# A change to a kernel

A Trainium2 kernel in raw Bass. Each change is traced through the code before it is run; then its result is given, and at the end why.

## The inputs

From the reference program:

~~~python
kernel_name = 'mk_gps_d2_gnn_r16_e6b60b'
~~~

The reference program's inputs, by name, type and shape:

~~~text
x: float32 [6250, 256]
src: int32 [100000]
dst: int32 [100000]
edge_attr_10: float32 [100000, 10]
edge_attr_4: float32 [100000, 4]
L0_gnn_W1: float32 [256, 1024]
L0_gnn_b1: float32 [1024]
L0_gnn_gamma: float32 [1024]
L0_gnn_beta: float32 [1024]
L0_gnn_W2: float32 [1024, 256]
L0_gnn_b2: float32 [256]
L0_mix_w_norm1: float32 [256]
L0_mix_w_qkv: float32 [256, 768]
L0_mix_w_out: float32 [256, 256]
L0_mix_b_out: float32 [256]
L0_mix_w_norm2: float32 [256]
L0_ffn_router_w1: float32 [256, 128]
L0_ffn_router_b1: float32 [128]
L0_ffn_router_w2: float32 [128, 6]
L0_ffn_router_b2: float32 [6]
L0_ffn_expert_w1: float32 [6, 256, 256]
L0_ffn_expert_b1: float32 [6, 256]
L0_ffn_expert_w2: float32 [6, 256, 256]
L0_ffn_expert_b2: float32 [6, 256]
L0_ffn_expert_w3: float32 [6, 256, 256]
L0_ffn_expert_b3: float32 [6, 256]
L1_gnn_w_00_0: float32 [64, 64]
L1_gnn_w_11_0: float32 [64, 64]
L1_gnn_w_01_1: float32 [64, 64]
L1_gnn_w_10_1: float32 [64, 64]
L1_gnn_fc_w1: float32 [10, 64]
L1_gnn_fc_w2: float32 [64, 1]
L1_mix_Wqkv: float32 [1536, 256]
L1_mix_Wout: float32 [256, 512]
L1_mix_bout: float32 [256]
L1_ffn_Wr: float32 [256, 8]
L1_ffn_br: float32 [8]
L1_ffn_W1: float32 [8, 256, 512]
L1_ffn_b1: float32 [8, 512]
L1_ffn_W2: float32 [8, 512, 256]
L1_ffn_b2: float32 [8, 256]
L1_ffn_gamma: float32 [256]
L1_ffn_beta: float32 [256]
~~~

## The kernel

This version passes the check below. Parts that the changes do not touch are left out, as marked.

~~~python
import math
from contextlib import ExitStack
import concourse.bass as bass
from concourse import mybir
F32 = mybir.dt.float32
I32 = mybir.dt.int32
U32 = mybir.dt.uint32
ALU = mybir.AluOpType
ACT = mybir.ActivationFunctionType
AX = mybir.AxisListType.X
ds = bass.ds
N, D, E = 6250, 256, 100000
P = 128
TN = 125
BN = 2 * TN
NB = N // BN
DC = D // P
WIN = 48
NPAD = N + WIN
CUT = 112
NTILE = -(-E // P)
NG = NTILE // 2
# ... lines 23 to 30 left out
H1, HD1 = 8, 64
# ... lines 32 to 37 stand in the diff
RW = 258
NPADS = NE0 + NJ - -(-2 * N // JOB)
BATCHES = [(b, min(b + 2, NB)) for b in range(0, NB, 2)]
RING = 12
RB = 20
# ... lines 43 to 46 left out
        self.sem, self.names, self.at = sem, names, 0
    def done(self, ins, name):
        assert self.names[self.at % len(self.names)] == name, (self.names, self.at, name)
        self.at += 1
        ins.then_inc(self.sem, 1)
    def wait(self, eng, i, name):
        value = i * len(self.names) + self.names.index(name) + 1
        if not isinstance(value, int) or value > 0:
            eng.wait_ge(self.sem, value)
# ... lines 56 to 58 left out
    def start(self, ins, u):
        ins.then_inc(self.sems[u], 16)
# ... lines 61 to 63 left out
    def wait(self, eng, u, h):
        value = 16 * self.per * (h + 1)
        if not isinstance(value, int) or value > 0:
            eng.wait_ge(self.sems[u], value)
def pipeline(eng, n, stages, unroll=2, loop=True):
    deepest = max(lag for _, lag in stages)
    steps = n + deepest
# ... lines 71 to 89 left out
def gps_kernel(nc, A, out):
    top = ExitStack()
    sem_names = iter(range(10000))
    def sem(name):
        return top.enter_context(nc.semaphore(f"{name}_{next(sem_names)}"))
# ... lines 95 to 97 left out
    class Phase:
# ... lines 99 to 106 left out
        def sb(self, name, shape, dt=F32):
            return self.ctx.enter_context(nc.sbuf_tensor(f"{self.name}_{name}", shape, dt))
# ... lines 109 to 111 left out
        def steps(self, name, *names):
            return Steps(self.sem(name), *names)
        def landing(self, name, slots, per=1):
            return Landing([self.sem(f"{name}{u}") for u in range(slots)], per)
    def sb(name, shape, dt=F32):
        return top.enter_context(nc.sbuf_tensor(name, shape, dt))
# ... lines 118 to 123 left out
    with top:
        ps = top.enter_context(nc.psum_tensor("ps", [P, 8, 512], F32))
        ident = sb("ident", [P, P])
        ones = sb("ones", [P, P])
        iota = sb("iota", [P, P])
        idx = sb("idx", [P, RR * ST], I32)
        wts = sb("wts", [P, RR * ST, 4])
        neg_half = sb("neg_half", [P, 16])
# ... lines 132 to 145 left out
        rel = tables.enter_context(nc.sbuf_tensor("rel_all", [P, NG, 2], F32))
        left = tables.enter_context(nc.sbuf_tensor("left_all", [P, NG, 2], F32))
# ... lines 148 to 154 left out
        x2_d = scratch("x2_d", (N, D))
        xm_d = scratch("xm_d", (N, D))
        xmT_d = scratch("xmT_d", (NB, P, DC * BN))
        x3_d = scratch("x3_d", (N, D))
        f3T_d = scratch("f3T_d", (2 * NB, P, DC * TN))
        f3_d = scratch("f3_d", (N, D))
# ... lines 161 to 188 left out
        def timeline(n_steps, *plans):
            starts = [({s: i for i, s in enumerate(when)}, stages) for when, stages in plans]
            for s in range(n_steps):
                for at, stages in starts:
                    for fn, lag in stages:
                        if s - lag in at:
                            fn(at[s - lag])
        def every(first, period, n):
            return [first + period * i for i in range(n)]
        def tile_of(dram, i):
            return dram[ds(i * TN, TN), :]
# ... lines 200 to 203 left out
        NT, full = 2 * NB, 96
        MEETS = [(int(reach(k * P, -1)) // TN, min(int(reach(min(k * P + P, E) - 1, 1)), N - 1) // TN)
                 for k in range(NTILE)]
# ... lines 207 to 212 stand in the diff
            dst = dstf[:, 0:NTILE].rearrange("p (g j) -> p g j", j=2)
            lo_t = ph.sb("lo_t", [P, NTILE])
            hi_t = ph.sb("hi_t", [P, NTILE])
# ... lines 216 to 221 stand in the diff
            xn = ph.sb("xn", [TN, NT, D])
            st = ph.sb("st", [TN, NT, 6])
            mv = ph.sb("mv", [TN, NT, 2])
            pre = ph.sb("pre", [TN, 2, NT])
            rs = ph.sb("rs", [TN, 2, NT])
            shift = ph.sb("shift", [TN, NT])
            s_in, s_f, s_t, s_c, s_b, s_x, s_g, s_tab, s_fill = (ph.sem(n) for n in
                                                                 ("in", "f", "t", "c", "b", "x", "g", "tab", "fill"))
            LB = 5
            x_in = ph.landing("xin", NB, 2)
            xn_out = ph.sem("xn_out")
            pres = ph.steps("pres", "pre")
            root = ph.steps("root", "root")
            shifted = ph.steps("shifted", "shift")
            normed = ph.steps("normed", "t0", "t1")
            with nc.Block() as block:
# ... lines 238 to 269 left out
                def _(e):
# ... lines 271 to 274 left out
                    for tab, side in ((lo_t, 0), (hi_t, 1)):
                        k = 0
                        while k < NTILE:
                            run = next((q for q in range(k, NTILE) if MEETS[q][side] != MEETS[k][side]), NTILE)
# ... lines 279 to 284 stand in the diff
                        root.done(e.tensor_tensor(rs[:, :, at], pre[:, :, at],
                                                  neg_half[0:TN, 0:1].unsqueeze(1).broadcast_to([TN, 2, 2 * LB]),
# ... lines 287 to 302 left out
                def _(e):
                    box = [0]
                    s_v = ph.sem("v")
                    def step(ins):
                        chained(e, ins, s_v, box)
                    def row_stats(b):
                        for i in range(LB * b, LB * (b + 1)):
                            x_in.wait(e, i, 0)
                            for t in range(2):
                                ins = e.bn_stats(st[:, 2 * i + t, :], xin[:, 2 * i + t, :])
                        step(ins)
                        for k in range(2 * LB * b, 2 * LB * (b + 1)):
                            ins = e.bn_aggr(mv[:, k, :], st[:, k, :])
# ... lines 316 to 328 left out
                    for k in range(2):
                        e.tensor_copy(raw_f[:, k, :], raw_i[:, k, :]).then_inc(s_f, 1)
# ... lines 331 to 339 left out
                    shifts(0)
# ... lines 341 to 347 stand in the diff
                    shifts(2)
# ... lines 349 to 356 left out
                    step(e.tensor_scalar(turns[:, 0, :], base[0:1, :], float(RING1), float(RING1), ALU.is_ge, ALU.mult))
                    step(e.tensor_scalar(turns[:, 1, :], base[0:1, :], 2.0 * RING1, float(RING1), ALU.is_ge, ALU.mult))
# ... lines 359 to 366 stand in the diff
                    shifts(3)
                    row_stats(4)
                    step(e.tensor_scalar(ok[:, :, :], ok[:, :, :], -1.0, 1.0, ALU.mult, ALU.add))
                    e.tensor_reduce(bad[:, 1:2], ok[:, :, :].rearrange("p g j -> p (g j)"), AX, ALU.add).then_inc(s_g, 1)
# ... lines 371 to 382 left out
        with Phase("p3f") as ph:
            rows = ph.sb("rows", [TN, NT, D])
# ... lines 385 to 389 left out
            hot = ph.sb("hot", [P, TN])
            s_rows, s_hot, s_sum, s_add = (ph.sem(n) for n in ("rows", "hot", "sum", "add"))
# ... lines 392 to 455 left out
        with Phase("g1") as ph:
            GR, HR, SR, RG, LEAD, AR = 23, 14, 4, 12, 10, 3
            got = ph.sb("got", [P, GR, D])
            hot = ph.sb("hot", [P, HR, WIDE * TN])
# ... lines 460 to 475 left out
            k1 = ph.sb("k1", [TN, 2, D])
            v1 = ph.sb("v1", [TN, 2, DC, P + HD0])
# ... lines 478 to 482 left out
            bout = ph.sb("bout", [TN, D])
# ... lines 484 to 512 left out
            ready = ph.steps("ready", "hot")
# ... lines 514 to 530 left out
            accd = ph.steps("accd", "acc")
# ... lines 532 to 541 left out
            roots = ph.steps("roots", "root")
# ... lines 543 to 549 left out
            QKV = every(2, 12, NB)
            MIX = [QKV[-1] + 20]
            ATT = every(MIX[0] + 6, 9, NT)
            WTS = every(90, 20, ST)
            UPS = []
# ... lines 555 to 742 left out
                        accd.done(e.tensor_tensor(kv_acc[:, :], kv_acc[:, :], ps[:, 3, 0:DC * (P + HD0)], ALU.add), "acc")
# ... lines 744 to 773 left out
                        hsum.done(e.tensor_tensor(xa[:, i % AR, :], xa[:, i % AR, :], bout[:, :], ALU.add), "xb")
# ... lines 775 to 810 left out
                    def step(ins):
                        chained(e, ins, s_v, box)
# ... lines 813 to 953 left out
        class RowNorm:
            def __init__(self, ph, name, writes, tiles=2, bufs=2):
                self.tiles, self.bufs = tiles, bufs
                self.st = ph.sb(f"{name}_st", [TN, bufs, tiles, 6])
                self.mv = ph.sb(f"{name}_mv", [TN, bufs, tiles, 2])
                self.pre = ph.sb(f"{name}_pre", [TN, bufs, tiles])
                self.rs = ph.sb(f"{name}_rs", [TN, bufs, tiles])
                self.stats = ph.steps(f"{name}_stats", *(f"stats{t}" for t in range(tiles)), *(f"aggr{t}" for t in range(tiles)),
                                      "pre")
                self.root = ph.steps(f"{name}_root", "root")
                self.norm = ph.steps(f"{name}_norm", *writes)
                self.last = writes[-1]
            def row_stats(self, e, i, u, x):
                self.norm.wait(e, i - self.bufs, self.last)
                for t in range(self.tiles):
                    self.stats.done(e.bn_stats(self.st[:, u, t, :], x[:, t, :]), f"stats{t}")
                self.stats.wait(e, i, f"stats{self.tiles - 1}")
                e.sem_inc(s_held["DVE"], 1)
                for t in range(self.tiles):
                    self.stats.done(e.bn_aggr(self.mv[:, u, t, :], self.st[:, u, t, :]), f"aggr{t}")
                self.stats.wait(e, i, f"aggr{self.tiles - 1}")
                self.stats.done(e.tensor_scalar(self.pre[:, u, :], self.mv[:, u, :, 1], 1.0, LN_EPS,
                                                ALU.mult, ALU.add), "pre")
            def roots(self, e, i, u):
                self.stats.wait(e, i, "pre")
                self.root.done(e.tensor_tensor(self.rs[:, u, :], self.pre[:, u, :], neg_half[0:TN, 0:self.tiles],
                                               ALU.pow), "root")
            def scaled(self, e, u, t, dst, src):
                return e.tensor_scalar(dst, src, self.mv[:, u, t, 0:1], self.rs[:, u, t:t + 1],
                                       ALU.subtract, ALU.mult)
# ... lines 984 to 1019 left out
            before = ph.sb("before", [TN, TN])
# ... lines 1021 to 1038 left out
            count = ph.sb("count", [P, NE0])
# ... lines 1040 to 1043 left out
            done = ph.sb("done", [P, NJ, NE0])
# ... lines 1045 to 1052 left out
            s_count, s_pad = ph.sem("count"), ph.sem("pad")
# ... lines 1054 to 1057 left out
            sums1 = ph.steps("sums", "b2", "x1")
            ln = RowNorm(ph, "ln", ("f0", "f1"))
            turn = ph.steps("turn", "turn")
            copied = ph.steps("copied", "cols")
# ... lines 1062 to 1220 left out
                    def step(ins):
                        chained(e, ins, s_v, box)
# ... lines 1223 to 1332 left out
        with Phase("p6") as ph:
            WB, XB, YB, ZB = 3, 4, 4, 3
# ... lines 1335 to 1341 left out
            to = ph.sb("to", [P, YB, 2], I32)
            z = wj[0:TN, :, 0:4 * D].rearrange("p r (k t f) -> p r k t f", k=2, t=2)
            acc = ph.sb("acc", [TN, ZB, 2, D])
            xm = ph.sb("xm", [TN, ZB, 2, D])
            xmT = ph.sb("xmT", [P, ZB, DC * BN])
# ... lines 1347 to 1351 left out
            weights = ph.steps("weights", "w")
            ids = ph.steps("ids", "goes", "to")
            turn = ph.steps("turn", "x")
            copied = ph.steps("copied", "x")
            up = [ph.steps(n, "mm") for n in ("a", "b", "c")]
# ... lines 1357 to 1364 left out
            with nc.Block() as block:
# ... lines 1366 to 1476 left out
                def _(e):
# ... lines 1478 to 1489 left out
                        ids.done(e.tensor_tensor(to[:, j % YB, :], goes[:, j % YB, :], xr[:, j % XB, :, D], ALU.add), "to")
# ... lines 1491 to 1511 left out
                    def normed(i, u, h):
                        ln.root.wait(e, i, "root")
                        r = i % ZB
                        mturn.wait(e, i - ZB, "turn")
                        m_out.wait(e, r, i // ZB - 1)
                        for t in range(2):
                            ln.norm.done(ln.scaled(e, u, t, xm[:, r, t, 0:MUL], acc[:, r, t, 0:MUL]), f"s{t}")
                            ln.norm.done(ln.scaled(e, u, t, xm[:, r, t, MUL:D].rearrange("p (m i) -> p i m", m=3),
                                                   acc[:, r, t, MUL:D].rearrange("p (i m) -> p i m", m=3)), f"v{t}")
                    pipeline(e, NB, [(normed, 1), (mix, 0)], loop=False)
# ... lines 1522 to 1539 stand in the diff
        NCH, NV = -(-NTILE // P), P // UU
        def chunk_rows(n):
            left = E - n * P * P
# ... lines 1543 to 1545 left out
        with Phase("p8f") as ph:
            NW = (N + WIN - 1) // WIN
            msg = ph.sb("msg", [P, SL, NW * WIN])
            left = ph.sb("left", [P, NG, 2])
# ... lines 1550 to 1556 stand in the diff
            mt = ph.sb("mt", [P, SL, TN])
            w1b = ph.sb("w1b", [2 * K1, 2, C1])
# ... lines 1559 to 1566 stand in the diff
            s_idx, s_pe, s_dve, s_chain, s_act = (ph.sem(n) for n in ("idx", "go_pe", "go_dve", "chain", "go_act"))
            s_x2, s_mt, s_mm, s_y, s_st, s_go = (ph.sem(n) for n in ("x2", "mt", "mm", "y", "st", "go"))
            s_pad, s_eT, s_ec, s_hid, s_silu, s_w, s_wz = (ph.sem(n) for n in ("pad", "eT", "ec", "hid", "silu", "w", "wz"))
            with nc.Block() as block:
                @block.sync
                def _(e):
                    some = e.value_load(flag0[0:1, 1:2], min_val=0, max_val=E)
                    with e.If(some > 0):
                        e.dma_start(left[:, :, :].rearrange("p g j -> p (g j)"), left_d).then_inc(s_l, 16)
# ... lines 1576 to 1648 left out
                def _(e):
                    some = e.value_load(flag0[0:1, 1:2], min_val=0, max_val=E)
                    wt = wts[:, 0:NTILE, :].rearrange("p (g j) k -> p g j k", j=2)
                    with e.If(some > 0):
                        e.memset(msg[:, :, :], 0.0).then_inc(s_l, 1)
                        e.wait_ge(s_l, 16 * 4 + 1)
                        with e.Fori(0, NG) as g:
# ... lines 1656 to 1666 left out
                            with e.Fori(0, NW) as w:
# ... lines 1668 to 1676 left out
                                weighted(e, hotw, hot, wr, 1).then_inc(s_hot, 1)
                                e.wait_ge(s_sum, w + 1)
                                to = msg[:, :, ds(w * WIN, WIN)]
# ... lines 1680 to 1684 left out
                        with e.Fori(0, NT) as i:
                            e.tensor_copy(mt[:, :, :], msg[:, :, ds(i * TN, TN)]).then_inc(s_mt, 1)
                            e.wait_ge(s_x2, i * 16 + 16)
# ... lines 1688 to 1698 stand in the diff
            emb = ph.sb("emb", [P, P * K1])
# ... lines 1700 to 1702 left out
            hs = ph.sb("hs", [P, 2, UU, C1])
            hwr = ph.sb("hwr", [P, UU, C1])
            rad = ph.sb("rad", [P, P])
            half = ph.sb("half", [P, 22 * D])
# ... lines 1707 to 1709 left out
            v1 = half[0:TN, 14 * D:18 * D].rearrange("p (u n) -> p u n", u=2)
            k1 = half[0:TN, 18 * D:22 * D].rearrange("p (u n) -> p u n", u=2)
# ... lines 1712 to 1714 left out
            rs = ph.sb("rs", [TN, 2, H1])
            acc = ph.sb("acc", [P, IC, P])
            mix1 = ph.sb("mix1", [P, DC, D])
            wq = ph.sb("wq", [P, IC, D])
            wo = ph.sb("wo", [P, IC, D])
# ... lines 1720 to 1729 stand in the diff
            landed = ph.landing("got", GB, 2)
            ready = ph.steps("ready", "hot", "hotw")
# ... lines 1732 to 1739 left out
            scaled = ph.steps("scaled", "wr")
            summed = ph.steps("summed", "sums")
            added = ph.steps("added", "add")
# ... lines 1743 to 1748 left out
            kroot = ph.steps("kroot", "root")
# ... lines 1750 to 1773 stand in the diff
            ZERO = [b if b < RB else P9[b - RB] + 5 for b in range(NT)]
            REACH = [MEETS[2 * g + 1][1] for g in range(NG)]
            for b in range(RB, NT):
# ... lines 1777 to 1783 stand in the diff
            with nc.Block() as block:
                @block.sync
                def _(e):
                    for to, src in ((rel[:, :, :].rearrange("p g j -> p (g j)"), rel_d), (base[:, :], base_d)):
                        e.dma_start(to, src).then_inc(s_in, 16)
                    e.dma_start(wkv[:, :, :], chunked(A["L1_mix_WkvT"])).then_inc(s_w, 16)
                    def load_emb(n):
                        if n:
                            eturn.wait(e, NV * n - 1, "turn")
                        for at, rows, runs in chunk_rows(n):
                            e.dma_start(emb[at:at + rows, 0:runs * K1],
                                        A["edge_attr_10"][(n * P + at) * P:(n * P + at) * P + (rows - 1) * P + runs, :]
                                        .rearrange("(r q) f -> r (q f)", q=runs)).then_inc(e_in, 16)
# ... lines 1797 to 1801 left out
                    def load_kv(i):
# ... lines 1803 to 1806 left out
                    def load_rest(i):
                        e.dma_start(wq[:, :, :], chunked(A["L1_mix_Wq"])).then_inc(s_c, 16)
                        e.dma_start(wo[:, :, :], chunked(A["L1_mix_WoutT"])).then_inc(s_c, 16)
# ... lines 1810 to 1836 stand in the diff
                def _(e):
                    e.memset(w1b[:, :, :], 0.0).then_inc(s_wz, 1)
                    e.memset(emb[:, :], 0.0).then_inc(s_wz, 1)
                    def gather(g):
                        summed.wait(e, g - GB, "sums")
# ... lines 1842 to 1846 left out
                    def mask(i):
                        e.memset(same[:, :], 0.0).then_inc(s_z, 1)
                        e.wait_ge(s_z, 1)
# ... lines 1850 to 1857 stand in the diff
                        rows.wait(e, b - RB, "rows")
                        to = ring[:, :, cols(b)]
                        pads = [ring[:, :, RING1:RING1 + WIN]] if b % RB == 0 else []
                        for part in (*pads, to):
                            ins = e.activation(part, iota[:, 0:1].unsqueeze(2).broadcast_to([P, SL, part.shape[2]]), ACT.Copy)
                        blank.done(ins, "zero")
                    def square(i):
                        sizes.wait(e, i - 1, "sum")
                        dots.wait(e, i - 2, "dots")
# ... lines 1867 to 1871 left out
                    def roots(i):
                        sizes.wait(e, i, "prod")
                        kn.wait(e, i - 2, "k")
# ... lines 1875 to 1891 stand in the diff
                        hidden.wait(e, i - 2, "hid")
                        ecopy.done(e.activation(embT[:, i % 2, :], ps[0:UU * K1, 2, 0:P], ACT.Copy), "embT")
                    def do_silu(i):
                        hidden.wait(e, i, "hid")
                        rads.wait(e, i - 2, "mul")
# ... lines 1897 to 1904 stand in the diff
                    def centre(i):
                        e.wait_ge(s_w, 16)
                        heads = wkv[:, :, :].rearrange("p c (h d) -> p (c h) d", d=HD1)
                        e.tensor_reduce(means[:, :], heads, AX, ALU.add).then_inc(s_p, 1)
                        e.wait_ge(s_p, 2)
                        e.scalar_tensor_tensor(heads, means[:, :].unsqueeze(2).broadcast_to([P, DC * 2 * H1, HD1]),
                                               -1.0 / HD1, heads, ALU.mult, ALU.add).then_inc(s_p, 1)
                    def make_hot(g):
                        if g == 0:
# ... lines 1914 to 1924 stand in the diff
# ... lines 1925 to 1935 left out
                    def scale_weights(n):
                        rturn.wait(e, n, "T")
                        ready1.wait(e, P // 2 * (n - 1) - 1, "hotw")
# ... lines 1939 to 1941 left out
                    def accumulate(g):
                        at = e.value_load(base[0:1, g:g + 1], min_val=0, max_val=RING1 - 1)
                        summed.wait(e, g, "sums")
                        added.wait(e, g - 1, "add")
# ... lines 1946 to 1953 stand in the diff
                        at = (FOLD[i] % RB) * TN
                        to = ring[:, :, at:at + WIN]
                        folded.done(e.tensor_tensor(to, to, ring[:, :, RING1:RING1 + WIN], ALU.add), "pad")
                    def size(i):
                        u = i % 2
                        squares.wait(e, i, "v")
                        kroot.wait(e, i - 2, "root")
# ... lines 1961 to 1965 left out
                    def scale_k(i):
                        u = i % 2
                        kroot.wait(e, i, "root")
# ... lines 1969 to 1971 left out
                        dots.wait(e, i - 2, "dots")
# ... lines 1973 to 1988 stand in the diff
                    def mix_outer(i):
# ... lines 1990 to 2020 stand in the diff
                        landed.wait(e, g % GB, g // GB)
                        ready.wait(e, g, "hotw")
# ... lines 2023 to 2029 stand in the diff
                            e.wait_ge(e_in, 16 * sum(len(chunk_rows(m)) for m in range(n + 1)))
                            scaled.wait(e, n - 1, "wr")
                        ecopy.wait(e, i - 1, "embT")
                        eturn.done(e.transpose(ps[0:UU * K1, 2, 0:P], emb[:, v * UU * K1:(v + 1) * UU * K1], ident[:, :]), "turn")
                    def turn_radial(n):
# ... lines 2035 to 2037 left out
                    def hidden_of(i):
# ... lines 2039 to 2044 left out
                    def project(i):
# ... lines 2046 to 2048 left out
                        for bank, name, at in ((KB[i % 2], "k", 0), (V, "v", INNER)):
                            if name == "k":
                                kn.wait(e, i - 2, "k")
                            else:
                                squares.wait(e, i - 1, "copy")
# ... lines 2054 to 2056 left out
                            proj.done(mm, name)
# ... lines 2058 to 2067 stand in the diff
                        e.wait_ge(s_f, 1)
                        for j in range(IC):
# ... lines 2070 to 2072 left out
                    def mix_wq(i):
                        e.wait_ge(s_f, 2)
                        for c in range(DC):
                            for j in range(IC):
                                mm = e.matmul(ps[:, 3, c * D:(c + 1) * D], wq[:, j, c * P:(c + 1) * P], a1[:, j, :],
                                              start=(j == 0), stop=(j == IC - 1))
                        mm.then_inc(s_m, 1)
# ... lines 2080 to 2090 stand in the diff
                        for k in range(SL):
                            mm = e.matmul(to, ring[:, k, cols(i)], wm[:, k, :], start=False, stop=(k == SL - 1))
                        rows.done(mm, "rows")
                    def turned(i):
# ... lines 2095 to 2105 stand in the diff
            w2 = ph.sb("w2", [P, 2, FC, D])
# ... lines 2107 to 2114 left out
            wr = router.sb("wr", [P, DC, NE1])
# ... lines 2116 to 2175 left out
                    def step(ins):
                        chained(e, ins, s_v, box)
# ... lines 2178 to 2220 left out
            f3T = ph.sb("f3T", [P, 2, 2, DC * TN])
            hid = ph.sb("hid", [P, 2, 2, FC, BN])
            f3 = ph.sb("f3", [TN, 2, 2, D])
            x3 = ph.sb("x3", [TN, 2, 2, D])
# ... lines 2225 to 2231 left out
            sums = ph.steps("sums", "bias", "z")
# ... lines 2233 to 2339 left out
~~~

## The check

Each version is built for the chip and then run in the instruction-level simulator with its race detector on. The run must end, and the outputs must be finite and agree with the reference within bounds. A version can fail by a data race, a semaphore race, a deadlock, NaN or inf, wrong values, a read of memory that it has not written, or a refusal by the build. The simulator fills memory that was never written with NaN and refuses most reads of bytes that still belong to an earlier tile. The race detector takes semaphore waits and drains, with what follows from them, as order. Queue order serves between TensorE's matmuls and transposes, except in the row-tile case below; on another engine it does not order a compute instruction's write after an earlier compute instruction's read, whatever the distance. It also counts as data races, when nothing orders them, two engines on one PSUM bank and 32-partition quadrant, reads included; two matmuls from different row tiles of one tiling mode into one bank and quadrant; and two Pool instructions in which different Q7 cores both read or both write the same 16 partitions, the cores being counted from each operand's start partition. A wait on an engine's compute instruction covers its earlier compute instructions. Most reads of SBUF or PSUM bytes last written under another tensor's name are refused, padding included.

## Change 1, to the kernel above

~~~diff
--- before.py
+++ after.py
@@ -32,6 +32,7 @@
 NE1, F1 = 8, 512
 MUL = 64
 SPREAD = 4.0
+SPAN = 2 * P * N / E * (1 + 4.5 / math.sqrt(2 * P))
 JOB = 2 * P
 CAP = 26 * JOB
 NJ = (2 * N + NE0 * (JOB - 1)) // JOB
@@ -207,6 +208,7 @@
         OPENS = [min(k for k in range(NTILE) if MEETS[k][0] <= b <= MEETS[k][1]) for b in range(NT)]
         CLOSES = [max(k for k in range(NTILE) if MEETS[k][0] <= b <= MEETS[k][1]) for b in range(NT)]
         WIDE = max(hi - lo + 1 for lo, hi in MEETS)
+        WINS = [min(WIN, 4 * math.ceil((2 * SPAN * min((2 * g + 2) * P / E, 1.0) + 3) / 4)) for g in range(NG)]
         with Phase("p0") as ph:
             raw_i = ph.sb("raw_i", [RR, 2, RU], I32)
             raw_f = ph.sb("raw_f", [RR, 2, RU])
@@ -216,6 +218,7 @@
             base = ph.sb("base", [P, NG])
             turns = ph.sb("turns", [1, 2, NG])
             ok = ph.sb("ok", [P, NG, 2])
+            win_t = ph.sb("win_t", [P, NG])
             near = ph.sb("near", [P, NTILE])
             bad = ph.sb("bad", [P, 2])
             xin = ph.sb("xin", [TN, NT, D])
@@ -279,6 +282,10 @@
                             ins = e.memset(tab[:, k:run], float((MEETS[k][side] + side) * TN))
                             k = run
                         ins.then_inc(s_tab, 1)
+                    for w in sorted(set(WINS)):
+                        g, n = WINS.index(w), WINS.count(w)
+                        ins = e.memset(win_t[:, g:g + n], float(w))
+                    ins.then_inc(s_tab, 1)
                     for b in range(NB // LB):
                         pres.wait(e, b, "pre")
                         at = slice(2 * LB * b, 2 * LB * (b + 1))
@@ -341,7 +348,7 @@
                     row_stats(1)
                     shifts(1)
                     row_stats(2)
-                    e.wait_ge(s_tab, 2)
+                    e.wait_ge(s_tab, 3)
                     step(e.tensor_tensor(near[:, :], dstf[:, 0:NTILE], lo_t[:, :], ALU.is_ge))
                     step(e.tensor_tensor(left0[:, :], dstf[:, 0:NTILE], hi_t[:, :], ALU.is_lt))
                     step(e.tensor_tensor(near[:, :], near[:, :], left0[:, :], ALU.mult))
@@ -359,8 +366,8 @@
                     step(e.tensor_tensor(turns[:, 0, :], turns[:, 0, :], turns[:, 1, :], ALU.add))
                     step(e.tensor_tensor(base_i[:, :], base[0:1, :], turns[:, 0, :], ALU.subtract))
                     step(e.tensor_scalar(left[:, :, :], rel[:, :, :], 0.0, None, ALU.is_ge))
-                    step(e.scalar_tensor_tensor(ok[:, :, :], rel[:, :, :], float(WIN), left[:, :, :],
-                                                ALU.is_lt, ALU.mult))
+                    step(e.tensor_tensor(ok[:, :, :], rel[:, :, :], win_t[:, :].unsqueeze(2).broadcast_to([P, NG, 2]), ALU.is_lt))
+                    step(e.tensor_tensor(ok[:, :, :], ok[:, :, :], left[:, :, :], ALU.mult))
                     step(e.tensor_tensor(ok[:, :, :], ok[:, :, :], near[:, :].rearrange("p (g j) -> p g j", j=2), ALU.mult))
                     step(e.scalar_tensor_tensor(rel[:, :, :], rel[:, :, :], 1.0, ok[:, :, :], ALU.add, ALU.mult))
                     step(e.tensor_scalar(rel[:, :, :], rel[:, :, :], -1.0, None, ALU.add))
@@ -1522,18 +1529,18 @@
         layer0.close()
         SL, WK, IC = 7, 4 * WIN, H1 * HD1 // P
         INNER = H1 * HD1
-        def one_hot(e, to, offsets):
-            return e.tensor_tensor(to, iota[:, 0:WIN].unsqueeze(1).broadcast_to([P, 2, WIN]),
-                                   offsets.unsqueeze(2).broadcast_to([P, 2, WIN]), ALU.is_equal)
-        def weighted(e, to, hot, weights, j):
-            return e.tensor_tensor(to[:, j, :, :], hot[:, j, :].unsqueeze(1).broadcast_to([P, 4, WIN]),
-                                   weights[:, j, :].unsqueeze(2).broadcast_to([P, 4, WIN]), ALU.mult)
-        def edge_sums(e, bank, rows, hotw):
+        def one_hot(e, to, offsets, w=WIN):
+            return e.tensor_tensor(to, iota[:, 0:w].unsqueeze(1).broadcast_to([P, 2, w]),
+                                   offsets.unsqueeze(2).broadcast_to([P, 2, w]), ALU.is_equal)
+        def weighted(e, to, hot, weights, j, w=WIN):
+            return e.tensor_tensor(to[:, j, 0:4 * w].rearrange("p (k w) -> p k w", k=4),
+                                   hot[:, j, :].unsqueeze(1).broadcast_to([P, 4, w]),
+                                   weights[:, j, :].unsqueeze(2).broadcast_to([P, 4, w]), ALU.mult)
+        def edge_sums(e, bank, rows, hotw, w=WIN):
             for c in range(DC):
                 for j in range(2):
-                    at, n = (0, WK) if c == 0 else (WK, 3 * WIN)
-                    rhs = hotw[:, j, :, :].rearrange("p k w -> p (k w)")[:, c * WIN:WK]
-                    mm = e.matmul(ps[:, bank, at:at + n], rows[j][:, c * P:(c + 1) * P], rhs,
+                    at, n = (0, 4 * w) if c == 0 else (4 * w, 3 * w)
+                    mm = e.matmul(ps[:, bank, at:at + n], rows[j][:, c * P:(c + 1) * P], hotw[:, j, c * w:4 * w],
                                   start=(j == 0), stop=(j == 1))
             return mm
         UU, K1, C1 = 8, 10, 64
@@ -1550,7 +1557,7 @@
             now = ph.sb("now", [P, 2], I32)
             got = ph.sb("got", [P, 2, D])
             hot = ph.sb("hot", [P, 2, WIN])
-            hotw = ph.sb("hotw", [P, 2, 4, WIN])
+            hotw = ph.sb("hotw", [P, 2, WK])
             start = ph.sb("start", [P, 1])
             off = ph.sb("off", [P, 2])
             x2 = got[0:TN, 0, :]
@@ -1559,8 +1566,8 @@
             w2r = ph.sb("w2r", [P, C1])
             emb = ph.sb("emb", [P, 2, K1])
             embT = ph.sb("embT", [2 * K1, P])
-            hs = hotw[:, 0, :, :].rearrange("p k w -> p (k w)")[:, 0:2 * C1].rearrange("p (j c) -> p j c", j=2)
-            hwr = hotw[:, 1, :, :].rearrange("p k w -> p (k w)")[:, 0:2 * C1].rearrange("p (j c) -> p j c", j=2)
+            hs = hotw[:, 0, 0:2 * C1].rearrange("p (j c) -> p j c", j=2)
+            hwr = hotw[:, 1, 0:2 * C1].rearrange("p (j c) -> p j c", j=2)
             rad = ph.sb("rad", [P, 2])
             wr = ph.sb("wr", [P, 2, 4])
             s_l, s_rows, s_hot, s_sum, s_add = (ph.sem(n) for n in ("l", "rows", "hot", "sum", "add"))
@@ -1688,11 +1695,12 @@
                             e.wait_ge(s_mm, i + 1)
                             e.tensor_tensor(x2, x2, ps[0:TN, 1, 0:D], ALU.add).then_inc(s_y, 1)
         with Phase("g2") as ph:
-            GB, HR, BANKS, LEAD, P9R, FIRST = 13, 7, (0, 1), 4, 5, 22
+            GB, HR, BANKS, LEAD, FIRST = 13, 7, (0, 1), 5, 57
+            XI, XB, XR, FR = 5, 4, 8, 4
             ring = ph.sb("ring", [P, SL, RING1 + WIN])
             got = ph.sb("got", [P, 2 * GB, D])
             hot = ph.sb("hot", [P, HR, 2, WIN])
-            hotw = ph.sb("hotw", [P, HR, 2, 4, WIN])
+            hotw = ph.sb("hotw", [P, HR, 2, WK])
             rel = ph.sb("rel", [P, NG, 2])
             base = ph.sb("base", [1, NG], I32)
             wr = ph.sb("wr", [P, 2, P, 4])
@@ -1720,10 +1728,12 @@
             a1 = ph.sb("a1", [P, IC, D])
             same = ph.sb("same", [P, P])
             bout = ph.sb("bout", [TN, D])
-            xmT = half[:, 0:P9R * D].rearrange("p (u f) -> p u f", u=P9R)[:, :, 0:DC * TN].rearrange("p u (c n) -> p u c n", c=DC)
-            x2, xb, x3 = (half[0:TN, k * P9R * D:(k + 1) * P9R * D].rearrange("p (u f) -> p u f", u=P9R) for k in (1, 2, 3))
-            f3 = ph.sb("f3", [TN, P9R, D])
-            f3T = ph.sb("f3T", [P, P9R, DC, TN])
+            xmT = half[:, 0:XI * D].rearrange("p (u f) -> p u f", u=XI)[:, :, 0:DC * TN].rearrange("p u (c n) -> p u c n", c=DC)
+            x2 = half[0:TN, XI * D:2 * XI * D].rearrange("p (u f) -> p u f", u=XI)
+            xb = half[0:TN, 2 * XI * D:(2 * XI + XB) * D].rearrange("p (u f) -> p u f", u=XB)
+            x3 = half[0:TN, (2 * XI + XB) * D:(2 * XI + XB + XR) * D].rearrange("p (u f) -> p u f", u=XR)
+            f3 = ph.sb("f3", [TN, FR, D])
+            f3T = ph.sb("f3T", [P, FR, DC, TN])
             fsum = ph.sb("fsum", [P, DC, NT])
             s_in, s_w, s_c, s_p, s_z, s_m, s_f, s_o, s_wb, s_w2r, s_wz, s_wd = (
                 ph.sem(n) for n in ("in", "w", "c", "p", "z", "m", "f", "o", "wb", "w2r", "wz", "wd"))
@@ -1750,24 +1760,24 @@
             inverse = ph.steps("inverse", "inv")
             kn = ph.steps("kn", "k")
             dots = ph.steps("dots", "dots")
-            accd = ph.steps("accd", "acc")
-            x_in = ph.landing("xi", P9R, 2)
-            x_out, f_out, t_out = (ph.landing(n, P9R) for n in ("xo", "fo", "to"))
+            x_in = ph.landing("xi", XI, 2)
+            x_out = ph.landing("xo", XR)
+            f_out, t_out = (ph.landing(n, FR) for n in ("fo", "to"))
             rows = ph.steps("rows", "rows")
             biased = ph.steps("biased", "xb")
             sums3 = ph.steps("sums", "x3")
-            ln = RowNorm(ph, "ln", ("f",), tiles=1, bufs=P9R)
+            ln = RowNorm(ph, "ln", ("f",), tiles=1, bufs=XR)
             turn = ph.steps("turn", "turn")
             copied = ph.steps("copied", "c0", "c1")
             GROUPS = every(FIRST, 1, NG)
             UNITS = [(n, v) for n in range(NCH) for v in range(NV)]
-            RAD = [v if n == 0 else FIRST + P // 2 * (n - 1) + 7 * v // 2 for n, v in UNITS]
+            RAD = [3 * v if n == 0 else FIRST + P // 2 * (n - 1) + 13 * v // 4 for n, v in UNITS]
             CHUNKS = [RAD[NV * n + NV - 1] for n in range(NCH)]
             LOADS = [0, *(c + 2 for c in CHUNKS[:-1])]
             for n in range(NCH):
-                assert CHUNKS[n] + 8 <= FIRST + P // 2 * n + 1
+                assert CHUNKS[n] + 12 <= FIRST + P // 2 * n + 1
             KV = every(FIRST + 2, 4, NT)
-            MIX = [KV[-1] + 11]
+            MIX = [KV[-1] + 13]
             P9 = []
             for b in range(NT):
                 P9.append(max(FIRST + CLOSES[b] // 2 + LEAD, P9[-1] + 3 if b else MIX[0] + 3))
@@ -1777,7 +1787,9 @@
                 assert ZERO[b] < FIRST + OPENS[b - 1] // 2 + LEAD + 1, b
             assert sorted(ZERO) == ZERO
             FOLD = [b for b in range(RB, NT, RB)]
-            LAST_STEP = P9[-1] + 20
+            PAIRS = [P9[b] for b in range(1, NT, 2)]
+            F3 = [P9[b | 1] + 14 + b % 2 for b in range(NT)]
+            LAST_STEP = P9[-1] + 24
             def cols(b):
                 return slice((b % RB) * TN, (b % RB) * TN + TN)
             KB, V, DOTS = (3, 4), 5, 6
@@ -1810,27 +1822,27 @@
                         e.dma_start(bout[:, :], A["L1_mix_bout"].partition_broadcast(TN)).then_inc(s_c, 16)
                     def load(i):
                         if i == 0:
-                            accd.wait(e, NT - 1, "acc")
-                        rows.wait(e, i - P9R, "rows")
-                        x_in.start(e.dma_start(xmT[:, i % P9R, :, :],
+                            dots.wait(e, NT - 1, "dots")
+                        rows.wait(e, i - XI, "rows")
+                        x_in.start(e.dma_start(xmT[:, i % XI, :, :],
                                                xmT_d[i // 2].rearrange("p (c t n) -> p c t n", c=DC, t=2)[:, :, i % 2, :]),
-                                   i % P9R)
-                        biased.wait(e, i - P9R, "xb")
-                        x_in.start(e.dma_start(x2[:, i % P9R, :], tile_of(x2_d, i)), i % P9R)
+                                   i % XI)
+                        biased.wait(e, i - XI, "xb")
+                        x_in.start(e.dma_start(x2[:, i % XI, :], tile_of(x2_d, i)), i % XI)
                     def store_x3(i):
                         sums3.wait(e, i, "x3")
-                        x_out.start(e.dma_start(tile_of(x3_d, i), x3[:, i % P9R, :]), i % P9R)
+                        x_out.start(e.dma_start(tile_of(x3_d, i), x3[:, i % XR, :]), i % XR)
                     def store_f3(i):
                         ln.norm.wait(e, i, "f")
-                        f_out.start(e.dma_start(tile_of(f3_d, i), f3[:, i % P9R, :]), i % P9R)
+                        f_out.start(e.dma_start(tile_of(f3_d, i), f3[:, i % FR, :]), i % FR)
                     def store_f3T(i):
                         copied.wait(e, i, "c1")
-                        t_out.start(e.dma_start(f3T_d[i], f3T[:, i % P9R, :, :].rearrange("p c n -> p (c n)")), i % P9R)
-                    timeline(LAST_STEP, (LOADS[1:], [(lambda n: load_emb(n + 1), 0)]), (KV, [(load_kv, 0)]), ([20], [(load_rest, 0)]),
-                             (P9, [(load, 0), (store_x3, 6), (store_f3, 14), (store_f3T, 16)]))
-                    for u in range(P9R):
-                        for s in (x_out, f_out, t_out):
-                            s.wait(e, u, (NT - 1 - u) // P9R)
+                        t_out.start(e.dma_start(f3T_d[i], f3T[:, i % FR, :, :].rearrange("p c n -> p (c n)")), i % FR)
+                    timeline(LAST_STEP, (LOADS[1:], [(lambda n: load_emb(n + 1), 0)]), (KV, [(load_kv, 0)]), ([FIRST], [(load_rest, 0)]),
+                             (P9, [(load, 0), (store_x3, 6)]), (F3, [(store_f3, 1), (store_f3T, 4)]))
+                    for s, n in ((x_out, XR), (f_out, FR), (t_out, FR)):
+                        for u in range(n):
+                            s.wait(e, u, (NT - 1 - u) // n)
                     e.dma_start(fsum_d, fsum[:, :, :].rearrange("p c n -> p (c n)")).then_inc(s_o, 16)
                     e.wait_ge(s_o, 16)
                 @block.gpsimd
@@ -1850,8 +1862,11 @@
                         for q in range(2):
                             qs = slice(q * HD1, (q + 1) * HD1)
                             e.memset(same[qs, qs], 1.0 / N).then_inc(s_z, 1)
-                    timeline(LAST_STEP, (GROUPS, [(gather, 0)]), ([30], [(mask, 0)]),
-                             (P9, [(lambda i: ln.roots(e, i, i % P9R), 12)]))
+                    def roots(i):
+                        ln.stats.wait(e, 2 * i + 1, "pre")
+                        at = slice(2 * i % XR, 2 * i % XR + 2)
+                        ln.root.done(e.tensor_tensor(ln.rs[:, at, 0], ln.pre[:, at, 0], neg_half[0:TN, 0:2], ALU.pow), "root")
+                    timeline(LAST_STEP, (GROUPS, [(gather, 0)]), ([FIRST + 8], [(mask, 0)]), (PAIRS, [(roots, 15)]))
                 @block.scalar
                 def _(e):
                     def zero(b):
@@ -1875,17 +1890,19 @@
                         kroot.done(e.activation(rs[:, i % 2, :], pr[:, i % 2, :], ACT.Sqrt), "root")
                     def copy(i):
                         turn.wait(e, i, "turn")
-                        t_out.wait(e, i % P9R, i // P9R - 1)
+                        t_out.wait(e, i % FR, i // FR - 1)
                         for c in range(DC):
-                            copied.done(e.activation(f3T[:, i % P9R, c, :], ps[:, 5 + i % 2, c * TN:(c + 1) * TN], ACT.Copy,
+                            copied.done(e.activation(f3T[:, i % FR, c, :], ps[:, 5 + i % 2, c * TN:(c + 1) * TN], ACT.Copy,
                                                      accum_out=fsum[:, c, i:i + 1]), f"c{c}")
                     def weigh(g):
                         u, n, k = g % HR, g // (P // 2), 2 * g % P + 1
                         ready.wait(e, g, "hot")
                         scaled.wait(e, n, "wr")
                         summed.wait(e, g - HR, "sums")
+                        w = WINS[g]
                         for m in range(4):
-                            ins = e.activation(hotw[:, u, 1, m, :], hot[:, u, 1, :], ACT.Copy, scale=wr[:, n % 2, k, m:m + 1])
+                            ins = e.activation(hotw[:, u, 1, m * w:(m + 1) * w], hot[:, u, 1, 0:w], ACT.Copy,
+                                               scale=wr[:, n % 2, k, m:m + 1])
                         ready1.done(ins, "hotw")
                     def copy_emb(i):
                         eturn.wait(e, i, "turn")
@@ -1897,8 +1914,8 @@
                         silu.done(e.activation(hs[:, i % 2, :, :],
                                                ps[:, 7, 0:UU * C1].rearrange("p (u c) -> p u c", u=UU),
                                                ACT.Silu, scale=K1 ** -0.5), "silu")
-                    timeline(LAST_STEP, (GROUPS, [(weigh, 2)]), (RAD, [(do_silu, 4), (copy_emb, 2)]), (ZERO, [(zero, 0)]),
-                             (KV, [(square, 4), (roots, 6)]), (P9, [(copy, 15)]))
+                    timeline(LAST_STEP, (GROUPS, [(weigh, 3)]), (RAD, [(do_silu, 7), (copy_emb, 3)]), (ZERO, [(zero, 0)]),
+                             (KV, [(square, 5), (roots, 8)]), (F3, [(copy, 2)]))
                 @block.vector
                 def _(e):
                     e.memset(acc[:, :, :], 0.0).then_inc(s_p, 1)
@@ -1914,11 +1931,12 @@
                             e.wait_ge(s_in, 32)
                         summed.wait(e, g - HR, "sums")
                         u = g % HR
-                        ready.done(one_hot(e, hot[:, u, :, :], rel[:, g, :]), "hot")
+                        w = WINS[g]
+                        ready.done(one_hot(e, hot[:, u, :, 0:w], rel[:, g, :], w), "hot")
                         ready.wait(e, g, "hot")
                         n, k = g // (P // 2), 2 * g % P
                         scaled.wait(e, n, "wr")
-                        ready.done(weighted(e, hotw[:, u, :, :, :], hot[:, u, :, :], wr[:, n % 2, k:k + 2, :], 0), "hotw")
+                        ready.done(weighted(e, hotw[:, u, :, :], hot[:, u, :, 0:w], wr[:, n % 2, k:k + 2, :], 0, w), "hotw")
                     def radial(i):
                         if i == 0:
                             e.wait_ge(s_w2r, 16)
@@ -1946,8 +1964,9 @@
                         reach = min(REACH[g] + 1, NT - 1)
                         if g == 0 or reach > min(REACH[g - 1] + 1, NT - 1):
                             blank.wait(e, reach, "zero")
-                        to = ring[:, :, ds(at, WIN)]
-                        added.done(e.tensor_tensor(to, to, ps[:, BANKS[g % len(BANKS)], 0:SL * WIN].rearrange("p (k n) -> p k n", k=SL),
+                        w = WINS[g]
+                        to = ring[:, :, ds(at, w)]
+                        added.done(e.tensor_tensor(to, to, ps[:, BANKS[g % len(BANKS)], 0:SL * w].rearrange("p (k n) -> p k n", k=SL),
                                                    ALU.add), "add")
                     def fold(i):
                         added.wait(e, CLOSES[FOLD[i]] // 2, "add")
@@ -1973,16 +1992,11 @@
                         kn.done(e.tensor_tensor(k1[:, u, :].rearrange("p (h d) -> p h d", h=H1),
                                                 ps[0:TN, KB[u], :].rearrange("p (h d) -> p h d", h=H1),
                                                 rs[:, u, :].unsqueeze(2).broadcast_to([TN, H1, HD1]), ALU.mult), "k")
-                    def accumulate_kv(i):
-                        dots.wait(e, i, "dots")
-                        accd.wait(e, i - 1, "acc")
-                        flat = acc[:, :, :].rearrange("p j d -> p (j d)")
-                        accd.done(e.tensor_tensor(flat, flat, ps[:, DOTS, :], ALU.add), "acc")
                     def mix_masked(i):
                         e.wait_ge(s_z, 3)
-                        accd.wait(e, NT - 1, "acc")
-                        e.tensor_tensor(acc[:, :, :], acc[:, :, :], same[:, :].unsqueeze(1).broadcast_to([P, IC, P]),
-                                        ALU.mult).then_inc(s_f, 1)
+                        dots.wait(e, NT - 1, "dots")
+                        e.tensor_tensor(acc[:, :, :], ps[:, DOTS, :].rearrange("p (j d) -> p j d", j=IC),
+                                        same[:, :].unsqueeze(1).broadcast_to([P, IC, P]), ALU.mult).then_inc(s_f, 1)
                     def mix_inner(i):
                         e.wait_ge(s_m, 1)
                         e.tensor_copy(a1[:, :, :], ps[:, 5:7, :].rearrange("p b (k n) -> p (b k) n", k=2)).then_inc(s_f, 1)
@@ -1990,31 +2004,29 @@
                         e.wait_ge(s_m, 2)
                         e.tensor_copy(mix1[:, :, :], ps[:, 3, :].rearrange("p (c n) -> p c n", c=DC)).then_inc(s_f, 1)
                     def add_bias(i):
-                        r = i % P9R
                         if i == 0:
                             e.wait_ge(s_c, 48)
-                        x_in.wait(e, r, i // P9R)
-                        sums3.wait(e, i - P9R, "x3")
-                        biased.done(e.tensor_tensor(xb[:, r, :], x2[:, r, :], bout[:, :], ALU.add), "xb")
+                        x_in.wait(e, i % XI, i // XI)
+                        sums3.wait(e, i - XB, "x3")
+                        biased.done(e.tensor_tensor(xb[:, i % XB, :], x2[:, i % XI, :], bout[:, :], ALU.add), "xb")
                     def x3_of(i):
-                        r = i % P9R
+                        r = i % XR
                         rows.wait(e, i, "rows")
                         biased.wait(e, i, "xb")
-                        x_out.wait(e, r, i // P9R - 1)
-                        sums3.done(e.tensor_tensor(x3[:, r, :], ps[0:TN, 3 + i % 2, 0:D], xb[:, r, :], ALU.add), "x3")
+                        x_out.wait(e, r, i // XR - 1)
+                        sums3.done(e.tensor_tensor(x3[:, r, :], ps[0:TN, 3 + i % 2, 0:D], xb[:, i % XB, :], ALU.add), "x3")
                         sums3.wait(e, i, "x3")
                         ln.row_stats(e, i, r, x3[:, r:r + 1, :])
                     def f3_of(i):
-                        r = i % P9R
-                        ln.root.wait(e, i, "root")
-                        turn.wait(e, i - P9R, "turn")
-                        f_out.wait(e, r, i // P9R - 1)
-                        ln.norm.done(ln.scaled(e, r, 0, f3[:, r, :], x3[:, r, :]), "f")
+                        ln.root.wait(e, i // 2, "root")
+                        turn.wait(e, i - FR, "turn")
+                        f_out.wait(e, i % FR, i // FR - 1)
+                        ln.norm.done(ln.scaled(e, i % XR, 0, f3[:, i % FR, :], x3[:, i % XR, :]), "f")
                     timeline(LAST_STEP, (GROUPS, [(accumulate, LEAD + 1)]), ([P9[b] for b in FOLD], [(fold, 3)]),
-                             (RAD, [(radial, 5)]), (CHUNKS, [(scale_weights, 7)]), (GROUPS, [(make_hot, 1)]), ([FIRST], [(centre, 1)]),
-                             (KV, [(accumulate_kv, 9), (scale_k, 7), (size, 5)]),
+                             (RAD, [(radial, 9)]), (CHUNKS, [(scale_weights, 12)]), (GROUPS, [(make_hot, 1)]), ([FIRST], [(centre, 1)]),
+                             (KV, [(scale_k, 9), (size, 6)]),
                              (MIX, [(mix_masked, 0), (mix_inner, 2), (mix_outer, 4)]),
-                             (P9, [(f3_of, 13), (x3_of, 5), (add_bias, 3)]))
+                             (F3, [(f3_of, 0)]), (P9, [(x3_of, 5), (add_bias, 3)]))
                 @block.tensor
                 def _(e):
                     def sums(g):
@@ -2023,7 +2035,7 @@
                         ready1.wait(e, g, "hotw")
                         added.wait(e, g - len(BANKS), "add")
                         summed.done(edge_sums(e, BANKS[g % len(BANKS)], [got[:, 2 * (g % GB) + j, :] for j in range(2)],
-                                              hotw[:, g % HR, :, :, :]), "sums")
+                                              hotw[:, g % HR, :, :], WINS[g]), "sums")
                     def turn_emb(i):
                         n, v = UNITS[i]
                         if v == 0:
@@ -2058,10 +2070,10 @@
                     def products(i):
                         kn.wait(e, i, "k")
                         squares.wait(e, i, "copy")
-                        accd.wait(e, i - 1, "acc")
                         for j in range(IC):
                             js = slice(j * P, (j + 1) * P)
-                            mm = e.matmul(ps[:, DOTS, js], v1[:, i % 2, js], k1[:, i % 2, js], start=True, stop=True)
+                            mm = e.matmul(ps[:, DOTS, js], v1[:, i % 2, js], k1[:, i % 2, js],
+                                          start=(i == 0 and j == 0), stop=(i == NT - 1 and j == IC - 1))
                         dots.done(mm, "dots")
                     def mix_wo(i):
                         e.wait_ge(s_c, 48)
@@ -2080,11 +2092,11 @@
                     def product(i):
                         if i == 0:
                             e.wait_ge(s_f, 3)
-                        x_in.wait(e, i % P9R, i // P9R)
+                        x_in.wait(e, i % XI, i // XI)
                         sums3.wait(e, i - 2, "x3")
                         to = ps[0:TN, 3 + i % 2, 0:D]
                         for c in range(DC):
-                            e.matmul(to, xmT[:, i % P9R, c, :], mix1[:, c, :], start=(c == 0), stop=False)
+                            e.matmul(to, xmT[:, i % XI, c, :], mix1[:, c, :], start=(c == 0), stop=False)
                         added.wait(e, CLOSES[i] // 2, "add")
                         if i in FOLD:
                             folded.wait(e, FOLD.index(i), "pad")
@@ -2095,11 +2107,12 @@
                         ln.norm.wait(e, i, "f")
                         copied.wait(e, i - 2, "c1")
                         for c in range(DC):
-                            mm = e.transpose(ps[:, 5 + i % 2, c * TN:(c + 1) * TN], f3[:, i % P9R, c * P:(c + 1) * P],
+                            mm = e.transpose(ps[:, 5 + i % 2, c * TN:(c + 1) * TN], f3[:, i % FR, c * P:(c + 1) * P],
                                              ident[0:TN, 0:TN])
                         turn.done(mm, "turn")
-                    timeline(LAST_STEP, (GROUPS, [(sums, LEAD)]), (RAD, [(hidden_of, 3), (turn_emb, 1)]), (CHUNKS, [(turn_radial, 6)]),
-                             (KV, [(products, 8), (project, 3)]), (MIX, [(mix_wo, 1), (mix_wq, 3)]), (P9, [(turned, 14), (product, 4)]))
+                    timeline(LAST_STEP, (GROUPS, [(sums, LEAD)]), (RAD, [(hidden_of, 5), (turn_emb, 1)]), (CHUNKS, [(turn_radial, 11)]),
+                             (KV, [(products, 11), (project, 3)]), (MIX, [(mix_wo, 1), (mix_wq, 3)]), (F3, [(turned, 1)]),
+                             (P9, [(product, 4)]))
         with Phase("p11") as ph:
             FC = F1 // P
             w1 = ph.sb("w1", [P, 2, DC, F1])
~~~

### Trace

1. The diff, hunk by hunk.
   - `SPAN` and `WINS` give each group its own window width.
   - p0 adds `win_t`, a third `s_tab` increment, and a split `ok` test.
   - `one_hot`, `weighted` and `edge_sums` take `w`, and `hotw` is flattened to `[P, 2, WK]` (p8f) and `[P, HR, 2, WK]` (g2).
   - g2 replaces `P9R` by `XI=5, XB=4, XR=8, FR=4`, sets `LEAD` 5 and `FIRST` 57, and re-slices `half`.
   - `accd` goes, and `products` accumulates in PSUM bank 6.
   - Roots move to Pool in pairs, `F3` is a new schedule, and many lags change.

2. Widths. SPAN = 2·128·6250/100000·(1+4.5/16) = 20.5. NTILE = 782 and NG = 391. For g=0 the fraction is 0.00256, so (0.105+3)/4 rounds up to 1 and w=4. At g=195 it is about 0.502, giving 23.6/4 and w=24. At the end the fraction is 1, giving 44/4 and w=44. The list never decreases, so `WINS.index(w), WINS.count(w)` are contiguous runs and every column of `win_t` is written. Could an edge past w be lost? `ok` tests `rel < win_t`, so such an edge drops out of `rel`. The complement of `ok` feeds `bad`, and p8f runs on `some > 0` with default width 48. The lines forming the `left` table and flag are partly left out, but they read the same `ok`.

3. p0 order. The Pool memsets of `win_t` end in the third `s_tab` increment. VectorE's `e.wait_ge(s_tab, 3)` precedes the `ok` test, and a wait on the last covers earlier ones. The two new `tensor_tensor` steps go through `step`, which chains. Shapes are `[P, NG, 2]` against a broadcast `[P, NG, 1]`, legal in SBUF. The growth is 1,564 bytes per partition.

4. Edge sums. With w=44, c=0 writes columns 0:176 and c=1 176:308; with w=4 they write 0:16 and 16:28. `accumulate` reads 0:7w, so no unwritten PSUM column is read. The c=1 start clears the bank's bits after c=0 has finished both j, so no partial sum is lost. `weigh` writes `m*w:(m+1)*w` of j=1 and `weighted` 0:4w of j=0; the matmul reads `c*w:4*w`. `hot` is written and read at 0:w. Slot reuse waits `summed` g−7. p8f's `hs` is columns 0:128 of 192.

5. DOTS accumulation. Does the start flag on only one slice lose the other three? At i=0, j=0 start clears bank 6's bits in all four quadrants (M=128); j=1..3 find clear bits, so they overwrite and set. From i=1 all add. The Trainium skill's PSUM page gives this idiom: the first flag issued only, with disjoint columns. The printed bank users are 0,1 (sums), 2 (embT), 3,4 (k), 5 (V), 7 (hidden); `turn_radial`'s bank is left out. `mix_masked` waits `dots` 49 before reading, and `mix_wo` waits `s_f` 1 before banks 5:7 are consumed by `mix_inner`.

6. Waits removed with `accd`. `load(0)` now waits `dots` 49, so the products have read `v1`/`k1`. Those products had waited `kn` and `squares`, and `kn` follows `kroot` and the sizes, so earlier users of `half` are done. `acc`'s initial memset precedes `centre`'s `s_p` wait, so `mix_masked`'s overwrite is ordered.

7. `half` layout: xmT 0:5D, x2 5D:10D, xb 10D:14D, x3 14D:22D; exactly 22D, disjoint. xmT reuse waits `rows` i−5, x2 waits `biased` i−5, and xb waits `sums3` i−4.

8. x3 slot reuse. `x3_of(8)` writes slot 0, which `f3_of(0)` read on VectorE, where queue order does not count. The printed `norm.wait` comes after the write, inside `row_stats`. Is the write ordered? It waits `rows` 8. On TensorE, `turned(0)` at F3[0]+1 = P9[1]+15 waited `ln.norm` 0, while `product(8)` comes at P9[8]+4 ≥ P9[1]+25, later in that queue. So `rows` 8 implies norm 0. For an odd tile, `turned(1)` at P9[1]+16 comes before `product(9)` likewise. The store is covered by `x_out`.

9. RowNorm with paired roots. Pool's `roots(i)` waits `stats` 2i+1 "pre"; slots are 0:2, 2:4, 4:6, 6:8. `pre` of tile 2i+1 follows norm 2i−7, and norm 2i−8 precedes it, so `pre` and `rs` are free. `f3_of` waits root i//2, the pair holding its tile. Operands are `[125, 2]` on Pool in SBUF, legal.

10. f3 and f3T. `f3_of` waits `turn` i−4 and `f_out` slot i%4; `copy` waits `t_out`. F3 is P9[1]+14, P9[1]+15, P9[3]+14, ..., distinct because P9 steps are at least 3. The final waits use (49−u)//n, the last trip in each slot.

11. Deadlock by steps. `f3_of(2i)` at P9+14 waits for Pool work at P9+15. Pool's gather in that step needs `sums` of thirteen groups earlier, at step P9+7, which needs `added` from a step near P9+6, already issued by VectorE. No cycle. KV: project +3, square +5, size +6, roots +8, scale_k +9, products +11 with spacing 4; `dots` i−2 falls at +3 and `kn` i−2 at +1, earlier than their waiters. RAD: spacing at least 3, lags 1,3,5,7,9; ecopy i−1 falls at or before RAD, before turn_emb at +1.

12. Asserts. CHUNKS[0] = 45, so 57 ≤ 58. For n≥1, 57+64(n−1)+48+12 is below 57+64n+1. `make_hot(0)` is at 58, after `scale_weights(0)` at 57. First turn_emb of chunk 1 at 58 waits `scaled` 0. KV ends at 255, MIX is 268, and P9[0] is at least 271. ZERO[20] is about 276. Its bound depends on `reach`, left out; a quadratic spread, suggested by SPAN, puts it near 300.

13. ZERO, FOLD and accumulate. Accumulation of the closing group is at most P9+1, before fold at +3 and product at +4. LAST_STEP = P9+24 covers store_f3T at P9+19.

14. Forecast: the riskiest new access is the x3 overwrite in an eight-slot ring, closed by `ln.norm.wait(e, i, "f")` in `turned` ahead of `product`. The accumulating bank 6 closes by its single start. No fault was found; remaining doubt lies in unseen lines. A pass is expected.

Verdict before the run: it passes the check (chance of passing: 83 in 100).

### Result

The version passed the check.

## Why change 1 passed

A near version deadlocked:

~~~text
DeadlockException: Deadlock detected!
simulate(): machine quiescent with 11 timeline(s) still parked — deadlock:
  Core 0: ACT waits for PE, PE waits for ACT.
  The program has branches, so an instruction said to be still to come may never run.
  Core 0: ACT is stuck at I-28753 (Activation, kernel.py:1910): g2_hidden (Sem137) is 0 and must be >= 1. PE I-43352 (Matmult, kernel.py:2055) would add 1, but comes 2 instructions after I-43349, where PE is stuck; 111 more instructions would add to it.
[cut]
~~~

From that version to this one (the hunks that bear on the fault; 4 others are left out):

~~~diff
--- before.py
+++ after.py
@@ -1696,5 +1696,5 @@
                             e.tensor_tensor(x2, x2, ps[0:TN, 1, 0:D], ALU.add).then_inc(s_y, 1)
         with Phase("g2") as ph:
-            GB, HR, BANKS, LEAD, FIRST = 13, 7, (0, 1), 5, 27
+            GB, HR, BANKS, LEAD, FIRST = 13, 7, (0, 1), 5, 57
             XI, XB, XR, FR = 5, 4, 8, 4
             ring = ph.sb("ring", [P, SL, RING1 + WIN])
@@ -1772,5 +1772,5 @@
             GROUPS = every(FIRST, 1, NG)
             UNITS = [(n, v) for n in range(NCH) for v in range(NV)]
-            RAD = [v if n == 0 else FIRST + P // 2 * (n - 1) + 13 * v // 4 for n, v in UNITS]
+            RAD = [3 * v if n == 0 else FIRST + P // 2 * (n - 1) + 13 * v // 4 for n, v in UNITS]
             CHUNKS = [RAD[NV * n + NV - 1] for n in range(NCH)]
             LOADS = [0, *(c + 2 for c in CHUNKS[:-1])]
~~~

The easiest place to break is the embedding chain between TensorE and ScalarE, whose lags change 1 stretches. `turn_emb(i)` has `ecopy.wait(e, i - 1, "embT")`; `copy_emb(i)` has `hidden.wait(e, i - 2, "hid")`. `RAD = [3 * v if n == 0 ...` keeps the issue order compatible: `hidden_of(0)` is at step 5, `copy_emb(2)` at 9 and `turn_emb(3)` at 10.

The near version had `v` in place of `3 * v` with the same lags 1, 3 and 5. There `turn_emb(3)` was at step 4, `copy_emb(2)` and `hidden_of(0)` at 5. TensorE therefore met `turn_emb(3)` first, which waits for `copy_emb(2)`; that waits for hidden 0, which stands behind `turn_emb(3)`. The message fits: ACT's activation needs `g2_hidden` >= 1 at 0, and PE I-43352, which would add it, comes after stuck I-43349. Counting the diff's lines puts 1910 on `ecopy.done` in `copy_emb`. That I-43349 is `turn_emb(3)` is likely, as its wait is not printed.

`FIRST` 57 goes with the spacing: CHUNKS[0] becomes 45, and 45 + 12 = 57 meets the assert's 58. The deciding rule, a wait whose increment is queued behind it on a blocked engine, comes from code and message.

On a chip. No chip run of this version is shown, and a pass in the simulator leaves that open.

The trace in hindsight. Step 11 decided it: with spacing 3, `copy_emb(i-1)` falls at RAD[i], before `turn_emb(i)`. It did not test the other link, hidden i−2, on which the near version stopped; that falls at RAD[i] − 1, before `copy_emb(i)` at RAD[i] + 3.

Step 5 is false in its list: "The printed bank users are 0,1 (sums), 2 (embT), 3,4 (k), 5 (V), 7 (hidden)". `turned` also writes `ps[:, 5 + i % 2, ...]`, banks 5 and 6, `mix_wq` uses bank 3, and `product` uses banks 3 and 4. All come after `mix_masked` in the schedule.

Step 12 guessed the ZERO bound ("near 300") because `reach` is left out; the build settles that its assert holds. Step 3 took the `win_t` memsets as Pool's, with the block header left out. Step 1 is false in "Roots move to Pool in pairs": the `ln.roots` call that the diff removes already stood in the `@block.gpsimd` timeline, so only the pairing is new.

To carry over. When a change stretches stage lags across engines, recheck every cross-engine wait of the chain against the unit spacing, the i−1 and i−2 waits together, since a spacing that suited the old lags can put an increment behind the wait that needs it.
